# A change to a kernel

A Trainium2 kernel in raw Bass. Each change is traced through the code before it is run; then its result is given, and at the end why.

## The inputs

From the reference program:

~~~python
kernel_name = 'mk_gnn_preln_d1_gnn_r64_0b2905'
_drawn_inputs = setup_inputs
def setup_inputs(seed: int=0):
    np.random.seed(seed)
    _w = jnp.asarray
    def _rec_inputs():
        import jax
        import jax.numpy as jnp
        _gk = jax.random.key(seed)
        x = -0.000202 + 1 * jax.random.normal(jax.random.fold_in(_gk, 1), (100000, 64), jnp.float32)
        src = jax.random.randint(jax.random.fold_in(_gk, 2), (50000,), 0, 100000, jnp.int32)
        dst = jax.random.randint(jax.random.fold_in(_gk, 3), (50000,), 0, 100000, jnp.int32)
        _o = jnp.argsort(dst, stable=True)
        src = src[_o]
        dst = dst[_o]
        edge_attr_16 = 0.000196303 + 1.00016 * jax.random.normal(jax.random.fold_in(_gk, 11), (50000, 16), jnp.float32)
        return (x, src, dst, edge_attr_16)
    x, src, dst, edge_attr_16 = _rec_inputs()
    def _L0_gnn_setup():
        import jax, jax.numpy as jnp
        import numpy as np
        N, E = (100000, 25000)
        IN_DIM, OUT_DIM, EDGE_DIM, H = (64, 64, 16, 4)
        HD = OUT_DIM // H
        NEG_SLOPE = 0.2
        EPS_SOFTMAX = 1e-08
        EPS_LN = 1e-05
        key = jax.random.key(seed)
        ks = jax.random.split(key, 8)
        return {'x': jax.random.normal(ks[0], (N, IN_DIM), jnp.float32), 'edge_index': jax.random.randint(ks[1], (2, E), 0, N, jnp.int64 if jax.config.jax_enable_x64 else jnp.int32), 'edge_attr': jax.random.normal(ks[2], (E, EDGE_DIM), jnp.float32), 'W_node': jax.random.normal(ks[3], (IN_DIM, OUT_DIM), jnp.float32) / np.sqrt(IN_DIM), 'W_edge': jax.random.normal(ks[4], (EDGE_DIM, H), jnp.float32) / np.sqrt(EDGE_DIM), 'attn_src': jax.random.normal(ks[5], (H, HD), jnp.float32), 'attn_dst': jax.random.normal(ks[6], (H, HD), jnp.float32), 'ln_gamma': jnp.ones((OUT_DIM,), jnp.float32), 'ln_beta': jnp.zeros((OUT_DIM,), jnp.float32)}
    _L0_gnn_all = _L0_gnn_setup()
    _L0_gnn_in = {k: v for k, v in _L0_gnn_all.items() if k in ('W_node', 'W_edge', 'attn_src', 'attn_dst', 'ln_gamma', 'ln_beta')}
    del _L0_gnn_all
    return {'x': x, 'src': src, 'dst': dst, 'edge_attr_16': edge_attr_16, 'L0_gnn_W_node': _L0_gnn_in['W_node'], 'L0_gnn_W_edge': _L0_gnn_in['W_edge'], 'L0_gnn_attn_src': _L0_gnn_in['attn_src'], 'L0_gnn_attn_dst': _L0_gnn_in['attn_dst'], 'L0_gnn_ln_gamma': _L0_gnn_in['ln_gamma'], 'L0_gnn_ln_beta': _L0_gnn_in['ln_beta']}
def setup_inputs(seed=0):
    import zlib
    import numpy as np
    out = dict(_drawn_inputs(seed))
    spreads = {'L0_gnn_ln_gamma': (1.0, 0.2), 'L0_gnn_ln_beta': (0.0, 0.1)}
    factors = {'L0_gnn_attn_dst': 13.022, 'edge_attr_16': 2.869, 'L0_gnn_W_edge': 2.807}
    for name, (base, spread) in spreads.items():
        noise = np.random.default_rng([zlib.crc32(name.encode()), seed]).standard_normal(out[name].shape)
        drawn = base * np.exp(spread * noise) if base else spread * noise
        out[name] = jnp.asarray(drawn.astype(out[name].dtype))
    for name, factor in factors.items():
        out[name] = (out[name] * factor).astype(out[name].dtype)
    return out
~~~

## The kernel

This version passes the check below. Parts that the changes do not touch are left out, as marked.

~~~python
# ... lines 1 to 7 stand in the diff
    def enter(self, step, first, per_step):
        self.before, self.per_step = self.base + self.n, per_step
        self.base, self.n = per_step * step + (self.before - per_step * first), 0
    def leave(self, turns):
        assert self.n == self.per_step, (self.n, self.per_step)
        self.base, self.n = self.before + self.per_step * turns, 0
    def link(self, instruction):
        instruction.then_inc(self.sem, 1)
        self.n += 1
        self.engine.wait_ge(self.sem, self.base + self.n)
def wait(engine, sem, value):
    if not (isinstance(value, int) and value <= 0):
        engine.wait_ge(sem, value)
class Unit:
    def __init__(self, u, kind, idx, turn, slot, ring, half=0):
        self.u, self.kind, self.idx, self.turn = u, kind, idx, turn
        self.slot, self.ring, self.half = slot, ring, half
def gnn_layer_kernel(nc, x, src, dst, edge_attr, w_node, w_edge, attn_src, attn_dst, gamma, beta, out):
    f32, i32 = mybir.dt.float32, mybir.dt.int32
    ALU, ACT, AX = mybir.AluOpType, mybir.ActivationFunctionType, mybir.AxisListType
    P = 128
    N, F = x.shape
    E, ED = edge_attr.shape
    H = w_edge.shape[1]
    HD = F // H
    EPS_LN, EPS_SOFTMAX, NEG_SLOPE = 1e-5, 1e-8, 0.2
    U = 14
    EDGES = -(-E // (P * U)) * U
    CHUNKS = EDGES // U
    LAST_E = E - (P - 1) * EDGES
    ROWS = N // P // 2 * 2
    DC = 2 * U
    REST = ROWS - (CHUNKS - 1) * DC
    TAIL = N - P * ROWS
# ... lines 42 to 47 stand in the diff
    G = F + H
    BANK = 512
    UH = U // 2
    SQUARES = BANK + UH * G
    assert U * F <= SQUARES and SQUARES + U <= 2 * BANK and UH * G <= BANK and UH % 2 == 1
    ctx = ExitStack()
    with ctx:
        def sb(name, shape, dt=f32):
            return ctx.enter_context(nc.sbuf_tensor(name, shape, dt))
        def sem(name):
# ... lines 58 to 71 stand in the diff
        fix_f = sb("fix_f", [P, 4])
        ident = sb("ident", [P, P])
        center = sb("center", [P, P])
# ... lines 75 to 77 left out
        w_pair_edge = sb("w_pair_edge", [P, 2, 2, G])
        first_h = sb("first_h", [P, F])
        first_x = sb("first_x", [P, F])
        fix_row = sb("fix_row", [P, F])
        fix_tmp = sb("fix_tmp", [P, F])
        fix_stat = sb("fix_stat", [P, 8])
        ones_pair = sb("ones_pair", [P, 2])
# ... lines 85 to 93 stand in the diff
        xT = sb("xT", [P, 2, U * F])
        squares = sb("squares", [P, 2, U * F])
        relu = sb("relu", [P, 2, U * F])
        attn_b = relu[:, 0, 0:2 * F].rearrange("p (n f) -> p n f", n=2)
        attn_w = relu[:, 1, 0:2 * F].rearrange("p (n f) -> p n f", n=2)
        work = sb("work", [P, 2, U * F])
        var = sb("var", [P, 2, U])
        part = sb("part", [P, 2, U])
# ... lines 102 to 108 stand in the diff
        peak = sb("peak", [P, H, U + 1])
        args = sb("args", [P, 2, H, U])
        exps = sb("exps", [P, 2, H, U])
        decay4 = sb("decay4", [P, H, U + 1])
        inv = sb("inv", [P, H, U])
        mean = sb("mean", [P, U])
        peak_t = sb("peak_t", [P, H, U])
        head_add = sb("head_add", [P, G + H])
        head_sum = sb("head_sum", [P, G])
        head_peak = sb("head_peak", [P, H])
        R = G * (U + 1)
        decay = nodes[:, 0:R].rearrange("p (g k) -> p g k", g=G)
        terms = nodes[:, R:2 * R].rearrange("p (g k) -> p g k", g=G)
        sums = nodes[:, 2 * R:3 * R].rearrange("p (g k) -> p g k", g=G)
        psT = ctx.enter_context(nc.psum_tensor("psT", [P, 1024], f32))
        psC = ctx.enter_context(nc.psum_tensor("psC", [P, 1024], f32))
        psH = [ctx.enter_context(nc.psum_tensor(f"psH{r}", [P, 1024], f32)) for r in range(2)]
# ... lines 126 to 139 stand in the diff
        turned = sem("turned")
        turned_copied = sem("turned_copied")
# ... lines 142 to 157 left out
        final_done = sem("final_done")
# ... lines 159 to 172 left out
        PER_GATHER = 16 * U
        def unit1(s, i):
            if isinstance(s, int) and 6 * s + i >= UNITS:
                return unit2(0, 6 * s + i - UNITS)
            it, k = divmod(i, 3)
# ... lines 178 to 186 stand in the diff
        out_tail = out[P * ROWS:N, :].rearrange("(p j) f -> p (j f)", j=2)
        ends = relu[:, :, :].rearrange("p r c -> p (r c)")[:, 0:5 * G].rearrange("p (n g) -> p n g", n=5)
# ... lines 189 to 210 stand in the diff
            sp.dma_start(w_two[F:P, :], w_node).then_inc(weights_in, 16)
            for n, a in enumerate((attn_src, attn_dst)):
                sp.dma_start(attn_b[:, n, :], a.rearrange("h d -> (h d)").partition_broadcast(P)).then_inc(weights_in, 16)
            sp.dma_start(gamma_b[:, :], gamma.partition_broadcast(P)).then_inc(weights_in, 16)
# ... lines 215 to 233 stand in the diff
                    if t + 2 < CHUNKS - 1:
                        load_nodes(unit1(0, 3 * (t + 2) + i))
                    elif t + 2 == CHUNKS - 1:
                        base, at = DC * F, (CHUNKS - 1) * DC * F
                        if i == 1:
                            sp.dma_start(nodes[:, base:base + U * F], x_main[:, at:at + U * F]).then_inc(nodes_in[1][0], 16)
                            continue
# ... lines 241 to 246 stand in the diff
            sp.dma_start(out_main[:, at + U * F:ROWS * F],
                         done_rows[:, 1, 0:left, :].rearrange("p j f -> p (j f)")).then_inc(rows_stored[1], 16)
            sp.dma_start(out_tail, done_rows[0:PT, 1, left:left + 2, :].rearrange("p j f -> p (j f)"))\
                .then_inc(rows_stored[1], 16)
            for half in range(2):
# ... lines 252 to 350 stand in the diff
                last.then_inc(turned, 1)
            def take_mean(u):
                pe.wait_ge(turned_copied, u.u + 1)
                pe.wait_ge(relu_ready, u.u)
                for a in range(0, U * F, 512):
                    b = min(a + 512, U * F)
                    last = nc.tensor.matmul(psC[:, a:b], center[:, :], xT[:, u.ring, a:b], start=True, stop=True)
                last.then_inc(centered, 1)
            def project(u):
                pe.wait_ge(relu_ready, u.u + 1)
                pe.wait_ge(h_free, u.u + 1)
                ps = psH[u.ring]
                def edge_rows(m, first, end):
                    at = 2 * m + first
                    col = at * G if at < UH else BANK + (at - UH) * G
                    w = w_pair_edge[:, int(u.kind == "dst"), first:end].rearrange("p r g -> p (r g)")
                    nc.tensor.matmul(ps[:, col:col + (end - first) * G], relu[:, u.ring, m * P:(m + 1) * P], w,
                                     start=True, stop=True)
                for m in range(U // 2):
                    if u.kind == "node":
                        nc.tensor.matmul(ps[:, m * P:(m + 1) * P], relu[:, u.ring, m * P:(m + 1) * P],
                                         w_pair_centered[:, :], start=True, stop=True)
                    elif 2 * m + 1 == UH:
                        edge_rows(m, 0, 1)
                        edge_rows(m, 1, 2)
                    else:
                        edge_rows(m, 0, 2)
                    last = nc.tensor.matmul(ps[:, SQUARES + 2 * m:SQUARES + 2 * (m + 1)],
                                            squares[:, u.ring, m * P:(m + 1) * P], ones_pair[:, :],
                                            start=True, stop=True)
# ... lines 381 to 406 stand in the diff
            last.then_inc(ends_turned, 1)
            pe.wait_ge(totals_ready, 1)
            nc.tensor.transpose(psC[:, 0:G], totals[:, :], ident[0:G, 0:G]).then_inc(totals_turned, 1)
        @block.scalar
        def _(act):
            def copy_turned(u):
                act.wait_ge(turned, u.u + 1)
                nc.scalar.copy(xT[:, u.ring, :], psT[:, 0:U * F]).then_inc(turned_copied, 1)
            def square_and_relu(u):
                act.wait_ge(centered, u.u + 1)
                nc.scalar.square(squares[:, u.ring, :], psC[:, 0:U * F])
                nc.scalar.activation(relu[:, u.ring, :], psC[:, 0:U * F], ACT.Relu).then_inc(relu_ready, 1)
            def square_h(u):
                act.wait_ge(h_ready, u.u + 1)
                if u.kind == "node":
                    nc.scalar.square(work[:, u.ring, :], psH[u.ring][:, 0:U * F]).then_inc(h_squared, 1)
            def root(u):
                act.wait_ge(var_ready, u.u + 1)
                nc.scalar.sqrt(std[:, u.ring, :], var[:, u.ring, :]).then_inc(std_ready, 1)
# ... lines 426 to 447 left out
            def chunk(u, ahead):
                root(u)
                act.wait_ge(args_ready, u.idx + 1)
                nc.scalar.activation(exps[:, :, :, :], args[:, :, :, :], ACT.Exp).then_inc(exps_ready, 1)
                act.wait_ge(decay_ready, u.idx + 1)
# ... lines 453 to 455 left out
                nc.scalar.copy(decay[:, F:G, :], decay4[:, :, :]).then_inc(decay_long, 1)
# ... lines 457 to 459 left out
                act.wait_ge(y_centered, u.idx + 1)
                nc.scalar.square(work[:, 1, :], done_rows[:, u.slot].rearrange("p j f -> p (j f)")).then_inc(y_squared, 1)
                act.wait_ge(var2_ready, u.idx + 1)
# ... lines 463 to 465 left out
            with act.Fori(0, STEPS - 1) as s:
                for j in range(2):
                    chunk(unit2(s, j), unit2(s, j + 1))
            chunk(unit2(STEPS - 1, 0), unit2(STEPS - 1, 1))
            chunk(unit2(STEPS - 1, 1), None)
            act.wait_ge(ends_turned, 1)
            nc.scalar.copy(ends_t[:, 0:4, :].rearrange("p n q -> p (n q)"), psT[0:G, 0:512])
            nc.scalar.copy(ends_t[:, 4, :], psT[0:G, 512:512 + P]).then_inc(ends_turned, 1)
# ... lines 474 to 479 left out
        @block.vector
        def _(dve):
# ... lines 482 to 490 stand in the diff
            link(V.memset(ones_pair[:, :], 0.0))
            for r in range(2):
# ... lines 493 to 496 left out
            V.tensor_tensor(center[:, :], center[:, :], ident[:, :], ALU.add)
            dve.wait_ge(weights_in, 7 * 16)
            link(V.tensor_reduce(w_row[:, 0:1], w_two[:, :], AX.X, ALU.add))
            V.tensor_scalar(w_row[:, 1:2], w_row[:, 0:1], 1.0 / F, None, ALU.mult)
            for n in range(2):
                V.tensor_tensor(attn_w[:, n, :], w_two[:, :], attn_b[:, n, :], ALU.mult)
            link(V.memset(w_row[:, 2:3], 0.0))
            for r in range(2):
# ... lines 505 to 507 left out
                for n in range(2):
                    V.tensor_copy(w_pair_edge[lo:lo + F, n, r, 0:F], w_two[lo:lo + F, :])
                    last = V.tensor_reduce(w_pair_edge[lo:lo + F, n, r, F:G],
                                           attn_w[lo:lo + F, n, :].rearrange("p (h d) -> p h d", h=H), AX.X, ALU.add)
            last.then_inc(const_ready, 1)
# ... lines 513 to 517 left out
            dve.wait_ge(dst_in, 5 * 16)
            link(V.tensor_copy(dst_f[:, :], dst_int[:, :]))
            link(V.memset(dst_f[0:1, 0:1], -1.0))
# ... lines 521 to 527 stand in the diff
            V.tensor_tensor(head_end[:, :], head[:, 0:EDGES], head[:, 1:EDGES + 1], ALU.subtract)
            link(V.tensor_tensor(flag, flag, head[:, 0:EDGES], ALU.is_gt))
            link(V.scalar_tensor_tensor(flag, here, NONE, flag, ALU.subtract, ALU.mult))
            V.tensor_scalar(scatter_idx[:, :], flag, NONE, None, ALU.add)
            link(V.tensor_tensor(fix_f[:, 0:1], here[:, EDGES - 1:EDGES], nxt[:, EDGES - 1:EDGES], ALU.is_equal))
            link(V.tensor_tensor(fix_f[:, 1:2], fix_f[:, 0:1], head[:, EDGES - 1:EDGES], ALU.mult))
            link(V.tensor_tensor(fix_f[:, 2:3], head[:, 0:1], fix_f[:, 1:2], ALU.is_gt))
            link(V.scalar_tensor_tensor(fix_f[:, 3:4], here[:, 0:1], NONE, fix_f[:, 2:3], ALU.subtract, ALU.mult))
            V.tensor_scalar(fix_idx[:, :], fix_f[:, 3:4], NONE, None, ALU.add).then_inc(flags_ready, 1)
            def variances(u):
                dve.wait_ge(h_ready, u.u + 1)
                sq = psH[u.ring][:, SQUARES:SQUARES + U]
                if u.kind != "node":
                    V.tensor_scalar(var[:, u.ring, :], sq, 1.0 / F, EPS_LN, ALU.mult, ALU.add).then_inc(var_ready, 1)
                    return
                dve.wait_ge(h_squared, u.idx * 2 + (u.half + 1))
                V.tensor_scalar(part[:, 0, :], sq, EPS_LN / F, EPS_LN * EPS_LN, ALU.mult, ALU.add)
                link(V.tensor_reduce(part[:, 1, :], work[:, u.ring, :].rearrange("p (j f) -> p j f", f=F), AX.X, ALU.add))
                V.scalar_tensor_tensor(var[:, u.ring, :], part[:, 1, :], 1.0 / F, part[:, 0, :],
                                       ALU.mult, ALU.add).then_inc(var_ready, 1)
            def wide(ap, n=F):
                return ap.unsqueeze(2).broadcast_to([P, U, n])
            def every(ap):
                return ap.unsqueeze(1).broadcast_to([P, U, F])
            def edges_of(u):
                return psH[u.ring][:, :].rearrange("p (b c) -> p b c", b=2)[:, :, 0:UH * G]\
                    .rearrange("p b (j g) -> p b j g", g=G)
            def halves(ap):
                return ap.rearrange("p (b j) f -> p b j f", b=2)
            def wide_halves(ap, n):
                return ap.rearrange("p (b j) -> p b j", b=2).unsqueeze(3).broadcast_to([P, 2, UH, n])
            def scale(u):
                dve.wait_ge(std_ready, u.u + 1)
# ... lines 561 to 568 stand in the diff
                wait(dve, rows_stored[u.half], 16 * u.idx)
                V.tensor_tensor(done_rows[:, u.half], psH[u.ring][:, 0:U * F].rearrange("p (j f) -> p j f", f=F),
                                wide(rstd[:, u.ring, :]), ALU.mult).then_inc(h_free, 1)
            def add_residual(u):
                if u.kind == "src":
                    return
                y = done_rows[:, u.half]
                x_rows = nodes_v[:, u.slot, u.half * U:(u.half + 1) * U, :]
                dve.wait_ge(h_free, u.u + 3)
# ... lines 578 to 600 stand in the diff
                return ap.unsqueeze(2).broadcast_to([P, H, HD, U])
            def output(u, n):
                y = done_rows[:, u.slot, :, :]
# ... lines 604 to 613 stand in the diff
                dve.wait_ge(h_free, u.u + 3)
                link(V.tensor_tensor(y, y, agg, ALU.add))
                link(V.tensor_reduce(mean[:, :], y, AX.X, ALU.add))
                link(V.tensor_scalar(mean[:, :], mean[:, :], 1.0 / F, None, ALU.mult))
                V.tensor_tensor(y, y, wide(mean[:, :]), ALU.subtract).then_inc(y_centered, 1)
                dve.wait_ge(y_squared, n)
                link(V.tensor_reduce(part[:, 1, :], work[:, 1, :].rearrange("p (j f) -> p j f", f=F), AX.X, ALU.add))
                V.tensor_scalar(var[:, 1, :], part[:, 1, :], 1.0 / F, EPS_LN, ALU.mult, ALU.add).then_inc(var2_ready, 1)
                dve.wait_ge(std2_ready, n)
                link(V.reciprocal(rstd[:, 1, :], std[:, 1, :]))
# ... lines 624 to 647 stand in the diff
                                          cont4[:, :, :].rearrange("p h k -> p (h k)"),
                                          score[:, :, :].rearrange("p h k -> p (h k)"), 0.0, ALU.mult, ALU.max))
# ... lines 650 to 652 left out
                dve.wait_ge(exps_ready, u.idx + 1)
                V.tensor_tensor(decay4[:, :, 1:U + 1], exps[:, 1], cont4[:, :, 1:U + 1], ALU.mult).then_inc(decay_ready, 1)
                V.tensor_copy(terms[:, F:G, 1:U + 1], exps[:, 0])
                for h in range(H):
                    last = V.tensor_tensor(terms[:, h * HD:(h + 1) * HD, 1:U + 1],
                                           src_rows[:, at, h * HD:(h + 1) * HD].rearrange("p k d -> p d k"),
                                           exps[:, 0, h, :].unsqueeze(1).broadcast_to([P, HD, U]), ALU.mult)
                link(last)
                dve.wait_ge(decay_long, u.idx + 1)
# ... lines 662 to 674 left out
                for h in range(H):
                    last = V.tensor_tensor(agg[:, h * HD:(h + 1) * HD, :], sums[:, h * HD:(h + 1) * HD, 1:U + 1],
# ... lines 677 to 694 left out
            V.tensor_copy(ends[:, 4, :], head[:, EDGES - 1:EDGES].broadcast_to([P, G])).then_inc(ends_ready, 1)
# ... lines 696 to 712 left out
            V.tensor_tensor(totals, line[:, 9, 0:P], line[:, 10, 0:P], ALU.add).then_inc(totals_ready, 1)
# ... lines 714 to 725 left out
            V.tensor_scalar(fix_stat[:, 3:4], fix_stat[:, 2:3], 1.0 / F, EPS_LN, ALU.mult, ALU.add).then_inc(fix_var, 1)
# ... lines 727 to 730 left out
            V.tensor_tensor(fix_row[:, :], fix_row[:, :], first_x[:, :], ALU.add).then_inc(fix_done, 1)
# ... lines 732 to 748 left out
~~~

## The check

Each version is built for the chip and then run in the instruction-level simulator with its race detector on. The run must end, and the outputs must be finite and agree with the reference within bounds. A version can fail by a data race, a semaphore race, a deadlock, NaN or inf, wrong values, a read of memory that it has not written, or a refusal by the build. The simulator fills memory that was never written with NaN and refuses most reads of bytes that still belong to an earlier tile.

## Change 1, to the kernel above

~~~diff
--- before.py
+++ after.py
@@ -1,7 +1,8 @@
 import concourse.bass as bass
 from concourse import mybir
 from contextlib import ExitStack
-OWN_CHUNK = 21
+OWN_STEP = 24
+OWN_CHUNK = 19
 class Steps:
     def __init__(self, engine, sem):
         self.engine, self.sem, self.base, self.n = engine, sem, 0, 0
@@ -42,6 +43,10 @@
     PT = TAIL // 2
     assert CHUNKS % 2 == 0 and 0 < LAST_E <= EDGES and U < REST and REST + 2 <= DC and TAIL % 2 == 0
     UNITS = 3 * CHUNKS
+    SLOTS = 4
+    TURNS = CHUNKS // SLOTS
+    FULL_A = LAST_E // U
+    assert CHUNKS % SLOTS == 0 and FULL_A < CHUNKS - 2 and FULL_A % 2 == 1 and LAST_E % U
     STEPS = CHUNKS // 2
     ROWS_A = 112
     NONE = float(1 << 20)
@@ -58,14 +63,12 @@
             return ctx.enter_context(nc.semaphore(name))
         src_rows = sb("src_rows", [P, EDGES, F])
         src_score = sb("src_score", [P, EDGES, H])
-        attr = sb("attr", [P, EDGES, ED])
-        src_idx = sb("src_idx", [P, EDGES], i32)
+        row_idx = sb("row_idx", [P, 2 * EDGES], i32)
         dst_int = sb("dst_int", [P, EDGES + 2], i32)
         dst_f = sb("dst_f", [P, EDGES + 2])
         continues = sb("continues", [P, EDGES])
         head = sb("head", [P, EDGES + 1])
         head_end = sb("head_end", [P, EDGES])
-        gather_idx = sb("gather_idx", [P, EDGES], i32)
         scatter_idx = sb("scatter_idx", [P, EDGES], i32)
         flag = dst_int[:, 0:EDGES].bitcast(f32)
         fix_idx = sb("fix_idx", [P, 1], i32)
@@ -85,9 +88,10 @@
         gamma_b = sb("gamma_b", [P, F])
         beta_b = sb("beta_b", [P, F])
         wedge_b = sb("wedge_b", [P, ED, H])
-        idx_now = sb("idx_now", [P, 2, U], i32)
-        out_idx_now = sb("out_idx_now", [P, 2, U], i32)
-        gathered = sb("gathered", [P, 2, U, F])
+        idx_now = sb("idx_now", [P, SLOTS, U], i32)
+        out_idx_now = sb("out_idx_now", [P, SLOTS, U], i32)
+        gathered = sb("gathered", [P, SLOTS, U, F])
+        attr = sb("attr", [P, 2, U, ED])
         nodes = sb("nodes", [P, 2 * DC * F])
         nodes_v = nodes[:, :].rearrange("p (s j f) -> p s j f", s=2, f=F)
         done_rows = sb("done_rows", [P, 2, U, F])
@@ -102,7 +106,7 @@
         std = sb("std", [P, 2, U])
         rstd = sb("rstd", [P, 2, U])
         dscore = sb("dscore", [P, H, U])
-        escore = sb("escore", [P, H, U])
+        sscore = sb("sscore", [P, U, H])
         raw = sb("raw", [P, H, U])
         score = sb("score", [P, H, U + 1])
         cont4 = sb("cont4", [P, H, U + 1])
@@ -126,14 +130,16 @@
         weights_in = sem("weights_in")
         src_in = sem("src_in")
         dst_in = sem("dst_in")
-        attr_in = sem("attr_in")
+        attr_in = [sem(f"attr_in{s}") for s in range(2)]
+        attr_end_in = sem("attr_end_in")
         nodes_in = [[sem(f"nodes_in{s}{h}") for h in range(2)] for s in range(2)]
-        rows_gathered = [sem(f"rows_gathered{s}") for s in range(2)]
+        rows_gathered = [sem(f"rows_gathered{s}") for s in range(SLOTS)]
+        units_gathered = sem("units_gathered")
         rows_stored = [sem(f"rows_stored{s}") for s in range(2)]
-        rows_scattered = [sem(f"rows_scattered{s}") for s in range(2)]
+        rows_scattered = [sem(f"rows_scattered{s}") for s in range(SLOTS)]
         pads_set = sem("pads_set")
         idx_staged = sem("idx_staged")
-        out_idx_staged = sem("out_idx_staged")
+        scatters_begun = sem("scatters_begun")
         pool_const = sem("pool_const")
         const_ready = sem("const_ready")
         flags_ready = sem("flags_ready")
@@ -178,9 +184,8 @@
             return Unit(s * 6 + i, "node" if k else "src", s * 2 + it, s + it // 2, it % 2, i % 2, max(k - 1, 0))
         def unit2(s, j):
             return Unit(s * 2 + (UNITS + j), "dst", s * 2 + j, s + j // 2, j % 2, j % 2)
-        def partition_rows(dram, width):
-            return dram[0:(P - 1) * EDGES].rearrange("(p k) -> p k", p=P - 1) if width == 1 else \
-                dram[0:(P - 1) * EDGES, :].rearrange("(p k) d -> p k d", p=P - 1)
+        attr_main = edge_attr[0:(P - 1) * EDGES, :].rearrange("(p k) d -> p (k d)", p=P - 1)
+        attr_last = edge_attr[(P - 1) * EDGES:E, :].rearrange("k d -> (k d)")
         x_main = x[0:P * ROWS, :].rearrange("(p j) f -> p (j f)", j=ROWS)
         x_tail = x[P * ROWS:N, :].rearrange("(p j) f -> p (j f)", j=2)
         out_main = out[0:P * ROWS, :].rearrange("(p j) f -> p (j f)", j=ROWS)
@@ -189,22 +194,34 @@
         ends_t = squares[0:G, :, :].rearrange("p r c -> p (r c)")[:, 0:5 * P].rearrange("p (n q) -> p n q", n=5)
         line = xT[0:G, :, :].rearrange("p r c -> p (r c)")[:, 0:12 * (P + 1)].rearrange("p (n q) -> p n q", n=12)
         totals = line[:, 11, 0:P]
+        def gathered_rows(u):
+            return gathered[:, bass.ds(u.idx % SLOTS, 1)].rearrange("p s k f -> p (s k) f")
         def ends_ps(n):
             return psT[0:G, n * P:(n + 1) * P] if n < 4 else psT[0:G, 512:512 + P]
         @block.sync
         def _(sp):
-            def edge_parts(tile, dram, width, done):
-                full = partition_rows(dram, width)
+            def edge_parts(tile, dram, done):
+                full = dram[0:(P - 1) * EDGES].rearrange("(p k) -> p k", p=P - 1)
                 sp.dma_start(tile[0:ROWS_A], full[0:ROWS_A]).then_inc(done, 16)
                 sp.dma_start(tile[ROWS_A:P - 1], full[ROWS_A:P - 1]).then_inc(done, 16)
-                last = dram[(P - 1) * EDGES:E] if width == 1 else dram[(P - 1) * EDGES:E, :]
-                sp.dma_start(tile[P - 1:P, 0:LAST_E], last.unsqueeze(0)).then_inc(done, 16)
+                sp.dma_start(tile[P - 1:P, 0:LAST_E], dram[(P - 1) * EDGES:E].unsqueeze(0)).then_inc(done, 16)
+            def load_attr(u, last_rows):
+                to = attr[:, u.slot].rearrange("p k d -> p (k d)")
+                cols = bass.ds(u.idx * (U * ED), U * ED)
+                sp.dma_start(to[0:ROWS_A], attr_main[0:ROWS_A, cols]).then_inc(attr_in[u.slot], 16)
+                sp.dma_start(to[ROWS_A:P - 1], attr_main[ROWS_A:P - 1, cols]).then_inc(attr_in[u.slot], 16)
+                if last_rows:
+                    sp.dma_start(to[P - 1:P, 0:last_rows * ED],
+                                 attr_last[bass.ds(u.idx * (U * ED), last_rows * ED)].unsqueeze(0))\
+                        .then_inc(attr_in[u.slot], 16)
+                else:
+                    sp.sem_inc(attr_in[u.slot], 16)
             def load_nodes(u):
                 to = (2 * u.slot + u.half) * (U * F)
                 sp.dma_start(nodes[:, to:to + U * F], x_main[:, bass.ds(u.idx * (DC * F) + u.half * (U * F), U * F)])\
                     .then_inc(nodes_in[u.slot][u.half], 16)
-            sp.wait_ge(pads_set, 3)
-            edge_parts(src_idx[:, :], src, 1, src_in)
+            sp.wait_ge(pads_set, 2)
+            edge_parts(row_idx[:, 0:EDGES], src, src_in)
             for i in (1, 2, 4, 5):
                 load_nodes(unit1(0, i))
             sp.dma_start(w_two[0:F, :], w_node).then_inc(weights_in, 16)
@@ -215,19 +232,27 @@
             sp.dma_start(beta_b[:, :], beta.partition_broadcast(P)).then_inc(weights_in, 16)
             sp.dma_start(wedge_b[:, :, :].rearrange("p d h -> p (d h)"),
                          w_edge.rearrange("d h -> (d h)").partition_broadcast(P)).then_inc(weights_in, 16)
-            edge_parts(dst_int[:, 1:EDGES + 1], dst, 1, dst_in)
+            for i in (0, 3):
+                load_attr(unit1(0, i), U)
+            edge_parts(dst_int[:, 1:EDGES + 1], dst, dst_in)
             for to, at in ((dst_int[1:P, 0:1], EDGES - 1), (dst_int[0:P - 1, EDGES + 1:EDGES + 2], EDGES)):
                 step = dst[at:at + (P - 2) * EDGES + 1:EDGES]
                 sp.dma_start(to, step.unsqueeze(1), allow_slow_non_contiguous=True).then_inc(dst_in, 16)
-            edge_parts(attr[:, :, :], edge_attr, ED, attr_in)
             def store(u):
                 sp.wait_ge(rows_done, u.idx * 2 + (u.half + 1))
                 sp.dma_start(out_main[:, bass.ds(u.idx * (DC * F) + u.half * (U * F), U * F)],
                              done_rows[:, u.half].rearrange("p j f -> p (j f)")).then_inc(rows_stored[u.half], 16)
-            with sp.Fori(0, STEPS - 2) as s:
-                for i in (1, 2, 4, 5):
-                    store(unit1(s, i))
-                    load_nodes(unit1(s, i + 6))
+            def turn_over(s, last_rows):
+                for k in range(2):
+                    for i in (3 * k + 1, 3 * k + 2):
+                        store(unit1(s, i))
+                        load_nodes(unit1(s, i + 6))
+                    load_attr(unit1(s, 3 * k + 6), last_rows[k])
+            with sp.Fori(0, FULL_A // 2 - 1) as s:
+                turn_over(s, (U, U))
+            turn_over(FULL_A // 2 - 1, (U, LAST_E % U))
+            with sp.Fori(FULL_A // 2, STEPS - 2) as s:
+                turn_over(s, (0, 0))
             for t in range(CHUNKS - 4, CHUNKS - 1):
                 for i in (1, 2):
                     store(unit1(0, 3 * t + i))
@@ -241,6 +266,8 @@
                         sp.dma_start(nodes[:, base + U * F:base + REST * F], x_main[:, at + U * F:ROWS * F])\
                             .then_inc(nodes_in[1][1], 16)
                         sp.dma_start(nodes[0:PT, base + REST * F:base + (REST + 2) * F], x_tail).then_inc(nodes_in[1][1], 16)
+                if t + 2 < CHUNKS:
+                    load_attr(unit1(0, 3 * (t + 2)), 0)
             at, left = (CHUNKS - 1) * DC * F, REST - U
             store(unit1(0, UNITS - 2))
             sp.wait_ge(rows_done, 2 * CHUNKS)
@@ -252,99 +279,112 @@
                 sp.wait_ge(rows_stored[half], 16 * (CHUNKS + half))
         @block.gpsimd
         def _(pool):
-            def stage_gather(idx, u):
-                wait(pool, rows_gathered[u.slot], PER_GATHER * (u.turn + (STEPS if u.kind == "dst" else 0)))
-                nc.gpsimd.tensor_copy(idx_now[:, u.slot, :], idx[:, bass.ds(u.idx * U, U)]).then_inc(idx_staged, 1)
-            def stage_scatter(u):
-                wait(pool, rows_scattered[u.slot], PER_GATHER * u.turn)
-                nc.gpsimd.tensor_copy(out_idx_now[:, u.slot, :],
-                                      scatter_idx[:, bass.ds(u.idx * U, U)]).then_inc(out_idx_staged, 1)
-            def gather(u, prepare):
+            def group(transfer, meanwhile, place):
+                for k in range(U):
+                    if k == place:
+                        meanwhile()
+                    transfer(k)
+            def gather(slot, meanwhile, at=4):
+                group(lambda k: nc.gpsimd.indirect_dma_start(
+                    out=gathered[:, slot, k, :], out_offset=None, in_=x[:, :],
+                    in_offset=bass.IndirectOffsetOnAxis(ap=idx_now[:, slot, k:k + 1], axis=0),
+                    bounds_check=N - 1, oob_is_err=False).then_inc(rows_gathered[slot], 16), meanwhile, at)
+            def scatter(slot, place, meanwhile):
+                group(lambda k: nc.gpsimd.indirect_dma_start(
+                    out=out[:, :],
+                    out_offset=bass.IndirectOffsetOnAxis(ap=out_idx_now[:, place, k:k + 1], axis=0),
+                    in_=gathered[:, slot, k, :], in_offset=None,
+                    bounds_check=N - 1, oob_is_err=False).then_inc(rows_scattered[slot], 16), meanwhile, 4)
+            def report(turn, slot):
+                pool.wait_ge(rows_gathered[slot], (turn + 1) * PER_GATHER)
+                pool.sem_inc(units_gathered, 1)
+            def stage(now, indices, unit, first, end):
+                nc.gpsimd.tensor_copy(now[:, first:end, :].rearrange("p s k -> p (s k)"),
+                                      indices[:, bass.ds(unit * U, (end - first) * U)]).then_inc(idx_staged, 1)
                 pool.wait_ge(idx_staged, 1)
                 pool.sem_clear(idx_staged)
-                for k in range(U):
-                    if k == U - 1:
-                        prepare()
-                    nc.gpsimd.indirect_dma_start(
-                        out=gathered[:, u.slot, k, :], out_offset=None, in_=x[:, :],
-                        in_offset=bass.IndirectOffsetOnAxis(ap=idx_now[:, u.slot, k:k + 1], axis=0),
-                        bounds_check=N - 1, oob_is_err=False).then_inc(rows_gathered[u.slot], 16)
-            def scatter(u, prepare):
-                pool.wait_ge(out_idx_staged, 1)
-                pool.sem_clear(out_idx_staged)
-                for k in range(U):
-                    if k == U - 1:
-                        prepare()
-                    nc.gpsimd.indirect_dma_start(
-                        out=out[:, :],
-                        out_offset=bass.IndirectOffsetOnAxis(ap=out_idx_now[:, u.slot, k:k + 1], axis=0),
-                        in_=done_rows[:, u.slot, k, :], in_offset=None,
-                        bounds_check=N - 1, oob_is_err=False).then_inc(rows_scattered[u.slot], 16)
-            def next_src(u):
-                pool.wait_ge(turned, u.u - 5)
-                stage_gather(src_idx, u)
             pool.wait_ge(src_in, 48)
-            stage_gather(src_idx, unit1(0, 0))
-            gather(unit1(0, 0), lambda: stage_gather(src_idx, unit1(0, 3)))
+            stage(idx_now, row_idx, 0, 0, SLOTS)
+            gather(0, lambda: None)
             nc.gpsimd.memset(ident[:, :], 0.0).then_inc(pool_const, 1)
             pool.wait_ge(pool_const, 1)
             nc.gpsimd.affine_select(out=ident[:, :], in_=ident[:, :], compare_op=ALU.not_equal, fill=1.0, base=0,
                                     pattern=[[-1, P]], channel_multiplier=1).then_inc(pool_const, 1)
-            gather(unit1(0, 3), lambda: next_src(unit1(0, 6)))
-            with pool.Fori(0, STEPS - 2) as s:
-                for i in (6, 9):
-                    gather(unit1(s, i), lambda: next_src(unit1(s, i + 3)))
-            def next_dst(u):
-                pool.wait_ge(flags_ready, 1)
-                pool.wait_ge(turned, UNITS - 5 + 3 * u.slot)
-                stage_gather(gather_idx, u)
-            gather(unit1(STEPS - 1, 0), lambda: next_src(unit1(STEPS - 1, 3)))
-            gather(unit1(STEPS - 1, 3), lambda: next_dst(unit2(0, 0)))
-            gather(unit2(0, 0), lambda: next_dst(unit2(0, 1)))
-            def next_gather(u):
-                pool.wait_ge(final_done, u.idx - 1)
-                stage_gather(gather_idx, u)
-            def next_scatter(u):
-                pool.wait_ge(final_done, u.idx + 1)
-                stage_scatter(u)
-            gather(unit2(0, 1), lambda: None)
-            next_gather(unit2(0, 2))
+            for slot in range(1, SLOTS - 1):
+                gather(slot, lambda: report(0, slot - 1))
+            pool.wait_ge(flags_ready, 1)
+            def before_turn(turn):
+                pool.wait_ge(turned, 3 * SLOTS * (turn - 1) + 1)
+                report(turn - 1, SLOTS - 2)
+                stage(idx_now, row_idx, turn * SLOTS, 0, SLOTS - 1)
+            def within_turn(turn, slot):
+                pool.wait_ge(turned, 3 * SLOTS * (turn - 1) + (3 * slot + 4))
+                if slot == 0:
+                    report(turn - 1, SLOTS - 1)
+                else:
+                    report(turn, slot - 1)
+                if slot == 0:
+                    stage(idx_now, row_idx, turn * SLOTS + (SLOTS - 1), SLOTS - 1, SLOTS)
+            gather(SLOTS - 1, lambda: before_turn(1))
+            with pool.Fori(1, TURNS) as turn:
+                for slot in range(SLOTS - 1):
+                    gather(slot, lambda: within_turn(turn, slot))
+                gather(SLOTS - 1, lambda: before_turn(turn + 1))
+            for slot in range(SLOTS - 1):
+                gather(slot, lambda: within_turn(TURNS, slot))
+            gather(SLOTS - 1, lambda: report(TURNS, SLOTS - 2))
+            stage(out_idx_now, scatter_idx, 0, SLOTS - 1, SLOTS)
+            stage(out_idx_now, scatter_idx, 1, 0, SLOTS - 1)
             for half in range(2):
                 pool.wait_ge(rows_stored[half], 16 * (CHUNKS + half))
-            def gather_and_scatter(s, j):
-                gather(unit2(s, j + 2), lambda: next_scatter(unit2(s, j)))
-                scatter(unit2(s, j), lambda: next_gather(unit2(s, j + 3)))
-            for j in range(2):
-                gather_and_scatter(0, j)
-            with pool.Fori(1, STEPS - 2) as s:
-                for j in range(2):
-                    gather_and_scatter(s, j)
-            gather_and_scatter(STEPS - 2, 0)
-            gather(unit2(0, CHUNKS - 1), lambda: next_scatter(unit2(0, CHUNKS - 3)))
-            scatter(unit2(0, CHUNKS - 3), lambda: next_scatter(unit2(0, CHUNKS - 2)))
-            scatter(unit2(0, CHUNKS - 2), lambda: None)
-            next_scatter(unit2(0, CHUNKS - 1))
-            scatter(unit2(0, CHUNKS - 1), lambda: None)
+            pool.wait_ge(final_done, 1)
+            scatter(0, SLOTS - 1, lambda: None)
+            def while_scattering(turn, place):
+                pool.wait_ge(rows_scattered[place], (turn + 1) * PER_GATHER)
+                if place:
+                    report(turn + (TURNS + 1), place - 1)
+                else:
+                    report(turn + TURNS, SLOTS - 1)
+                    stage(idx_now, row_idx, turn * SLOTS + (CHUNKS + SLOTS), 0, SLOTS)
+            def while_gathering(turn, place):
+                if place == 0:
+                    stage(out_idx_now, scatter_idx, turn * SLOTS + SLOTS, SLOTS - 1, SLOTS)
+                elif place == SLOTS - 1:
+                    stage(out_idx_now, scatter_idx, turn * SLOTS + (SLOTS + 1), 0, SLOTS - 1)
+                if place < SLOTS - 1:
+                    next_finished(turn * SLOTS + (place + 2))
+            def next_finished(chunk):
+                pool.wait_ge(final_done, chunk + 1)
+                pool.sem_inc(scatters_begun, 1)
+            with pool.Fori(0, TURNS - 1) as turn:
+                for place in range(SLOTS):
+                    if place == 0:
+                        next_finished(turn * SLOTS + 1)
+                    scatter((place + 1) % SLOTS, place, lambda: while_scattering(turn, place))
+                    gather(place, lambda: while_gathering(turn, place), U - 1)
+            for place in range(SLOTS - 1):
+                pool.wait_ge(final_done, CHUNKS - SLOTS + place + 2)
+                scatter(place + 1, place, lambda: report(2 * TURNS - 1, SLOTS - 1) if place == 0 else None)
             pool.wait_ge(fix_done, 1)
             nc.gpsimd.indirect_dma_start(
                 out=out[:, :], out_offset=bass.IndirectOffsetOnAxis(ap=fix_idx[:, 0:1], axis=0),
                 in_=fix_row[:, :], in_offset=None, bounds_check=N - 1, oob_is_err=False).then_inc(fix_scattered, 16)
-            for slot in range(2):
-                pool.wait_ge(rows_scattered[slot], PER_GATHER * STEPS)
+            for slot in range(SLOTS):
+                pool.wait_ge(rows_scattered[slot], TURNS * PER_GATHER)
             pool.wait_ge(fix_scattered, 16)
         @block.tensor
         def _(pe):
-            def turn(u):
-                if u.kind == "src":
-                    pe.wait_ge(rows_gathered[u.slot], PER_GATHER * (u.turn + 1))
-                elif u.kind == "dst":
-                    pe.wait_ge(rows_gathered[u.slot], PER_GATHER * (u.turn + 1 + STEPS))
+            def turn(u, slot):
+                if u.kind != "node":
+                    pe.wait_ge(units_gathered, u.idx + (1 if u.kind == "src" else CHUNKS + 1))
                 else:
                     last = isinstance(u.idx, int) and u.u == UNITS - 1
                     pe.wait_ge(nodes_in[u.slot][u.half], 16 * (u.turn + 1 + last))
                 pe.wait_ge(turned_copied, u.u)
-                rows = gathered[:, u.slot] if u.kind != "node" else \
-                    nodes_v[:, u.slot, u.half * U:(u.half + 1) * U, :]
+                if u.kind != "node":
+                    rows = gathered[:, slot]
+                else:
+                    rows = nodes_v[:, u.slot, u.half * U:(u.half + 1) * U, :]
                 for m in range(U // 2):
                     last = nc.tensor.transpose(psT[:, m * P:(m + 1) * P],
                                                rows[:, 2 * m:2 * m + 2, :].rearrange("p j f -> p (j f)"), ident[:, :])
@@ -381,26 +421,28 @@
                 last.then_inc(h_ready, 1)
             pe.sem_inc(h_free, 2)
             pe.wait_ge(pool_const, 2)
-            turn(unit1(0, 0))
-            turn(unit1(0, 1))
+            turn(unit1(0, 0), 0)
+            turn(unit1(0, 1), None)
             pe.wait_ge(const_ready, 1)
             take_mean(unit1(0, 0))
-            with pe.Fori(0, STEPS - 1) as s:
-                for i in range(6):
-                    turn(unit1(s, i + 2))
+            with pe.Fori(0, TURNS - 1) as t:
+                for i in range(3 * SLOTS):
+                    turn(unit1(t * (SLOTS // 2), i + 2), (i + 2) // 3 % SLOTS)
+                    take_mean(unit1(t * (SLOTS // 2), i + 1))
+                    project(unit1(t * (SLOTS // 2), i))
+            for i in range(3 * SLOTS):
+                s = STEPS - SLOTS // 2
+                if i + 2 < 3 * SLOTS:
+                    turn(unit1(s, i + 2), (i + 2) // 3)
+                if i + 1 < 3 * SLOTS:
                     take_mean(unit1(s, i + 1))
-                    project(unit1(s, i))
-            for i in range(6):
-                if i < 4:
-                    turn(unit1(STEPS - 1, i + 2))
-                if i < 5:
-                    take_mean(unit1(STEPS - 1, i + 1))
-                project(unit1(STEPS - 1, i))
-            with pe.Fori(0, STEPS) as s:
-                for j in range(2):
-                    turn(unit2(s, j))
-                    take_mean(unit2(s, j))
-                    project(unit2(s, j))
+                project(unit1(s, i))
+            with pe.Fori(0, TURNS) as t:
+                for j in range(SLOTS):
+                    u = unit2(t * (SLOTS // 2), j)
+                    turn(u, j)
+                    take_mean(u)
+                    project(u)
             pe.wait_ge(ends_ready, 1)
             for n in range(5):
                 last = nc.tensor.transpose(ends_ps(n), ends[:, n, :], ident[:, :])
@@ -482,9 +524,8 @@
             V = nc.vector
             own = Steps(dve, dve_steps)
             link = own.link
-            V.memset(src_idx[96:P, :], 0).then_inc(pads_set, 1)
+            V.memset(row_idx[96:P, 0:EDGES], 0).then_inc(pads_set, 1)
             V.memset(dst_int[:, :], int(NONE)).then_inc(pads_set, 1)
-            V.memset(attr[96:P, LAST_E:, :], 0.0).then_inc(pads_set, 1)
             V.memset(center[:, :], 0.0)
             V.memset(w_pair_centered[:, :], 0.0)
             V.memset(w_pair_edge[:, :, :, :], 0.0)
@@ -521,7 +562,7 @@
             here, prev, nxt = dst_f[:, 1:EDGES + 1], dst_f[:, 0:EDGES], dst_f[:, 2:EDGES + 2]
             V.tensor_tensor(continues[:, :], here, prev, ALU.is_equal)
             V.tensor_scalar(head[:, 0:EDGES], here, dst_f[:, 0:1], None, ALU.is_equal)
-            V.tensor_scalar(gather_idx[:, :], here, float(N - 1), None, ALU.min)
+            V.tensor_scalar(row_idx[:, EDGES:2 * EDGES], here, float(N - 1), None, ALU.min)
             link(V.tensor_tensor(flag, here, nxt, ALU.not_equal))
             V.memset(continues[:, 0:1], 0.0)
             link(V.memset(head[:, EDGES:EDGES + 1], 0.0))
@@ -561,8 +602,9 @@
                 link(V.reciprocal(rstd[:, u.ring, :], std[:, u.ring, :]))
                 if u.kind == "src":
                     at = bass.ds(u.idx * U, U)
-                    V.tensor_tensor(halves(src_score[:, at, :]), edges_of(u)[:, :, :, F:G],
-                                    wide_halves(rstd[:, u.ring, :], H), ALU.mult)
+                    link(V.tensor_tensor(halves(sscore[:, :, :]), edges_of(u)[:, :, :, F:G],
+                                         wide_halves(rstd[:, u.ring, :], H), ALU.mult))
+                    V.tensor_tensor(src_score[:, at, :], src_score[:, at, :], sscore[:, :, :], ALU.add)
                     V.tensor_tensor(halves(src_rows[:, at, :]), edges_of(u)[:, :, :, 0:F],
                                     wide_halves(rstd[:, u.ring, :], F), ALU.mult).then_inc(h_free, 1)
                     return
@@ -578,23 +620,33 @@
                 link(V.tensor_tensor(y, y, every(gamma_b[:, :]), ALU.mult))
                 link(V.tensor_tensor(y, y, every(beta_b[:, :]), ALU.add))
                 V.tensor_tensor(y, y, x_rows, ALU.add).then_inc(rows_done, 1)
+            def attribute_scores(u):
+                if u.kind != "src":
+                    return
+                dve.wait_ge(attr_in[u.slot], 48 * (u.turn + 1))
+                tmp = work[:, u.ring, :].rearrange("p (k h d) -> p k h d", h=H, d=ED)
+                link(V.tensor_tensor(tmp, attr[:, u.slot].unsqueeze(2).broadcast_to([P, U, H, ED]),
+                                     wedge_b[:, :, :].rearrange("p d h -> p h d").unsqueeze(1)
+                                     .broadcast_to([P, U, H, ED]), ALU.mult))
+                link(V.tensor_reduce(src_score[:, bass.ds(u.idx * U, U), :], tmp, AX.X, ALU.add))
             def step(s, i):
                 variances(unit1(s, i))
                 add_residual(unit1(s, i - 1))
+                attribute_scores(unit1(s, i))
                 scale(unit1(s, i))
             variances(unit1(0, 0))
+            attribute_scores(unit1(0, 0))
             scale(unit1(0, 0))
             for i in range(1, 7):
                 step(0, i)
             with dve.Fori(1, STEPS - 1) as s:
-                own.enter(s, 1, 6 + 4 * 3)
+                own.enter(s, 1, OWN_STEP)
                 for i in range(1, 7):
                     step(s, i)
                 own.leave(STEPS - 2)
             for i in range(1, 6):
                 step(STEPS - 1, i)
             add_residual(unit1(STEPS - 1, 5))
-            dve.wait_ge(attr_in, 48)
             dve.wait_ge(rows_done, 2 * CHUNKS)
             link(V.memset(sums[:, :, U:U + 1], 0.0))
             def heads(ap):
@@ -604,10 +656,8 @@
                 agg = work[:, 0, :].rearrange("p (j f) -> p j f", f=F)
                 if isinstance(u.idx, int) and u.idx < 2:
                     dve.wait_ge(rows_stored[u.slot], 16 * (CHUNKS + u.slot))
-                else:
-                    dve.wait_ge(rows_scattered[u.slot], PER_GATHER * u.turn)
                 if isinstance(u.idx, int) and u.idx == 0:
-                    V.tensor_copy(first_x[:, :], gathered[:, u.slot, 0, :])
+                    V.tensor_copy(first_x[:, :], gathered[:, 0, 0, :])
                     V.tensor_scalar(first_h[:, :], edges_of(u)[:, 0, 0, 0:F], rstd[:, 0, 0:1], None, ALU.mult)
                 V.tensor_tensor(halves(y), edges_of(u)[:, :, :, 0:F], wide_halves(rstd[:, 0, :], F),
                                 ALU.mult).then_inc(h_free, 1)
@@ -624,24 +674,19 @@
                 link(V.tensor_tensor(y, y, wide(rstd[:, 1, :]), ALU.mult))
                 link(V.tensor_tensor(y, y, every(gamma_b[:, :]), ALU.mult))
                 link(V.tensor_tensor(y, y, every(beta_b[:, :]), ALU.add))
-                V.tensor_tensor(y, y, gathered[:, u.slot, :, :], ALU.add).then_inc(final_done, 1)
+                V.tensor_tensor(gathered_rows(u), y, gathered_rows(u), ALU.add).then_inc(final_done, 1)
             def chunk(u):
                 at = bass.ds(u.idx * U, U)
-                tmp = work[:, 1, :].rearrange("p (k h d) -> p k h d", h=H, d=ED)
                 V.tensor_copy(score[:, :, 0:1], peak[:, :, U:U + 1])
                 V.tensor_copy(terms[:, :, 0:1], sums[:, :, U:U + 1])
                 V.tensor_copy(cont4[:, :, 1:U + 1], continues[:, at].unsqueeze(1).broadcast_to([P, H, U]))
-                link(V.tensor_tensor(tmp, attr[:, at, :].unsqueeze(2).broadcast_to([P, U, H, ED]),
-                                     wedge_b[:, :, :].rearrange("p d h -> p h d").unsqueeze(1)
-                                     .broadcast_to([P, U, H, ED]), ALU.mult))
-                link(V.tensor_reduce(escore[:, :, :].rearrange("p h k -> p k h"), tmp, AX.X, ALU.add))
-                V.tensor_tensor(raw[:, :, :], src_score[:, at, :].rearrange("p k h -> p h k"), escore[:, :, :], ALU.add)
                 variances(u)
                 dve.wait_ge(std_ready, u.u + 1)
                 link(V.reciprocal(rstd[:, 0, :], std[:, u.ring, :]))
                 link(V.tensor_tensor(dscore[:, :, :].rearrange("p h (b j) -> p b j h", b=2),
                                      edges_of(u)[:, :, :, F:G], wide_halves(rstd[:, 0, :], H), ALU.mult))
-                link(V.tensor_tensor(raw[:, :, :], raw[:, :, :], dscore[:, :, :], ALU.add))
+                link(V.tensor_tensor(raw[:, :, :], src_score[:, at, :].rearrange("p k h -> p h k"), dscore[:, :, :],
+                                     ALU.add))
                 link(V.scalar_tensor_tensor(score[:, :, 1:U + 1], raw[:, :, :], NEG_SLOPE, raw[:, :, :],
                                             ALU.mult, ALU.max))
                 link(V.tensor_tensor_scan(peak[:, :, :].rearrange("p h k -> p (h k)"),
~~~

### Trace

1. The hunks in order.
   - Constants: `OWN_STEP = 24` is new, and `OWN_CHUNK` goes 21 to 19.
   - Shapes: `SLOTS`, `TURNS`, `FULL_A` are new.
   - Buffers: `attr` shrinks to two chunk slots. `row_idx` replaces `src_idx` and `gather_idx`. `idx_now`, `out_idx_now` and `gathered` get four slots. `sscore` replaces `escore`.
   - Semaphores: `attr_in` is split in two. `attr_end_in`, `units_gathered` and `scatters_begun` are new. `rows_gathered` and `rows_scattered` become four each. `out_idx_staged` goes.
   - Sync: attributes stream chunk by chunk, and `pads_set` is awaited at 2.
   - Pool: gather, report and scatter are rewritten.
   - Tensor: it waits `units_gathered`, with loops of 12 units and 4 units.
   - Vector: attribute scores move to pass one. The final rows go into `gathered`. The `rows_scattered` and `attr_in` waits are dropped.

2. Numbers: EDGES = 28·14 = 392, CHUNKS = 28, LAST_E = 50000 − 127·392 = 216, UNITS = 84, STEPS = 14, TURNS = 7, FULL_A = 15, remainder 6, PER_GATHER = 224. All asserts hold (28 % 4 = 0, 15 < 26, 15 odd). Space per partition: `attr` drops 25088 to 1792 bytes, `gathered` grows by 7168, the index stages by 224 in all, and `row_idx` equals the two buffers it replaces. The total falls.

3. Step counts. The old 6 + 4·3 = 18 was one reciprocal per unit plus three links per node unit. Each of the two src units (i = 3, 6) now adds the `sscore` link and two links in `attribute_scores`: 18 + 6 = 24. A chunk loses the `tmp` and `escore` links, and `raw` keeps its one link: 21 − 2 = 19. Both match the constants.

4. Attribute loads.
   - Chunks 0 and 1 come first. `sp.Fori(0, FULL_A // 2 - 1)` runs s = 0..5 and loads 2..13. `turn_over(6, (U, 6))` loads 14 full and 15 with 6 rows (15·14 + 6 = 216).
   - `Fori(7, 12)` loads 16..25. The tail t = 24, 25 loads 26 and 27. Every chunk is loaded once.
   - The last-row slice ends at 15·224 + 96 = 3456 = 216·16, in bounds.
   - Each load adds 48 to its slot: three DMAs, or two plus `sp.sem_inc(attr_in[u.slot], 16)`. Could increments of the next load meet the wait early? The next load of that slot follows `store(unit1(s, 3k+2))`, which waits `rows_done` from `add_residual`, issued after the src unit's wait and its linked read. So 48·(turn+1) has one meaning, and the overwrite of `attr` is ordered.

5. Partition 127 with the padding memset removed. Is anything read unwritten? Chunks 0 and 1 write all 14 rows of both slots there, so later partial loads leave old finite attributes. Those belong to padded edges with dst `NONE` = 1<<20, whose scatter index the bounds check drops. `here` differs from any real node, so `continues` is 0 where the padding starts, and no partition follows 127. Harmless.

6. `work[:, u.ring]` as `tmp`: 14·4·16 = 896 = U·F. Can the Scalar engine still be writing it? For u = 3 (ring 1) the earlier writer is node 1, consumed by a linked reduce in `variances`. The next writer is node 5: `project(5)` waits `h_free` ≥ 6, which is the initial 2 plus four scales, so `scale(3)` is done and `attribute_scores(3)` precedes it. For u = 0 the next writer is node 2, needing `h_free` ≥ 3, hence `scale(0)`. Closed by `pe.wait_ge(h_free, u.u + 1)`. `wedge_b` is covered by `weights_in` 7·16.

7. `src_score`: the reduce is linked, `sscore` is linked, then the sum is written in place. In pass two `raw` reads it together with the linked `dscore`. The Trainium skill says a same-engine read after a write needs a semaphore; these links provide it. The last sums of pass one are followed by many links before `chunk` reads them.

8. Pass-one gathers.
   - Slots 0..3 are staged from units 0..3. Slot 1's group reports slot 0, slot 2's reports slot 1, so `units_gathered` = 2.
   - Slot 3's group runs `before_turn(1)`: `turned` ≥ 1, report slot 2 (count 3), restage `idx_now` 0..2, whose gathers have all landed.
   - Turn 1: slot 0 starts after `turned` ≥ 1 (u = 0). `within_turn(1,0)` waits 4 (u = 3, slot 1 free), reports slot 3 (count 4) and restages slot 3. Then 7 (u = 6) and 10 (u = 9), then `before_turn(2)` waits 13 (u = 12).
   - Is 13 reachable? u = 12 needs count 5, which `within_turn(1,1)` gave.
   - Turn 6 ends waiting 73 (u = 72) and stages units 28..30, columns 392 on, after `flags_ready`. Turn 7 waits 76, 79, 82, all src units. Count becomes 31. No cycle.

9. Pass-two scatters.
   - Out indices: unit 0 in place 3, units 1..3 in places 0..2. `scatter(0, SLOTS - 1, ...)` sends chunk 0 after `final_done` ≥ 1 and both `rows_stored` waits.
   - Turn 0, place 0: `final_done` ≥ 2, scatter slot 1. Meanwhile `rows_scattered[0]` ≥ 224, report of slot 3 (count 32), stage units 32..35 when no gather is in flight, then gather slot 0 (chunk 4).
   - Place 1: `rows_scattered[1]` ≥ 224, report (8,0) = 9·224, count 33. Place 2 then asks `final_done` ≥ 5, i.e. chunk 4, which needs count 33. Reachable.
   - Place 3 scatters slot 0 with unit 4, staged after place 3's earlier use had completed through `rows_scattered[0]`.
   - Places 0..2 are restaged with units 5..7 after `rows_scattered[1..3]` were seen.

10. Last trips: turn 5 stages units 52..55, ending at column 784 = 2·392, and out units 24..27. Counts 52..55 come in the loop, and 56 in the final place 0. The final waits 26, 27, 28 need counts 54, 55, 56; each is already posted. Each slot is scattered 7 times, matching `TURNS * PER_GATHER`. `scatters_begun` has no printed waiter and only counts; `attr_end_in` is unused.

11. Tensor side: slots `(i + 2) // 3 % SLOTS` give 0 at i = 10, 11 (its src unit is i = 10, idx 4t+4). Passes t = 0..5, then s = 12 with units 72..83, so the last-node test sees an integer. Pass two gives idx 4t + j, slot j, waiting idx + 29.

12. Final write `V.tensor_tensor(gathered_rows(u), y, gathered_rows(u), ALU.add)`: the gather reached the Tensor engine through `units_gathered`, its transposes finished before `turned`, and the Vector engine is downstream of both. The operand is identical in place. A new gather waits for the scatter, which waits `final_done`. Dropping the `rows_scattered` wait is sound since `done_rows` no longer feeds a scatter; its Scalar reader is covered by `dve.wait_ge(y_squared, n)`. `first_x` is copied before slot 0 changes. `u.idx % SLOTS` on a loop value is builder behaviour that the printed lines do not settle.

13. No fault was found. The riskiest new access is the in-place final write to `gathered` against scatter and refill, closed by `pool.wait_ge(rows_scattered[place], (turn + 1) * PER_GATHER)` and `next_finished`. Forecast: the version passes, with residual doubt over the symbolic modulo and the omitted lines.

Verdict before the run: it passes the check (chance of passing: 82 in 100).

### Result

The version passed the check.

## Why change 1 passed

A near version deadlocked:

~~~text
DeadlockException: Deadlock detected!
simulate(): machine quiescent with 6 timeline(s) still parked — deadlock:
  The program has branches, so an instruction said to be still to come may never run.
  Core 0: PL is stuck at I-523 (DMACopy, kernel.py:288): it waits for descriptor-ring space: Sem111 is 0 and must be >= 448.
  Core 0: SP is stuck at I-3730 (FusedRegOps, just before kernel.py:243): rows_done (Sem136) is 12 and must be >= 13. DVE I-2927 (TensorTensor, kernel.py:613) adds 1 on each pass of its loop, and DVE is stuck in that loop at I-3776; 7 more instructions would add to it.
[cut]
~~~

From that version to this one (the hunks that bear on the fault; one other is left out):

~~~diff
--- before.py
+++ after.py
@@ -280,24 +280,22 @@
         @block.gpsimd
         def _(pool):
-            def group(transfer, meanwhile):
+            def group(transfer, meanwhile, place):
                 for k in range(U):
-                    if k == 4:
+                    if k == place:
                         meanwhile()
                     transfer(k)
-            def gather(slot, meanwhile):
+            def gather(slot, meanwhile, at=4):
                 group(lambda k: nc.gpsimd.indirect_dma_start(
                     out=gathered[:, slot, k, :], out_offset=None, in_=x[:, :],
                     in_offset=bass.IndirectOffsetOnAxis(ap=idx_now[:, slot, k:k + 1], axis=0),
-                    bounds_check=N - 1, oob_is_err=False).then_inc(rows_gathered[slot], 16), meanwhile)
+                    bounds_check=N - 1, oob_is_err=False).then_inc(rows_gathered[slot], 16), meanwhile, at)
             def scatter(slot, place, meanwhile):
-                pool.sem_clear(rows_scattered[slot])
                 group(lambda k: nc.gpsimd.indirect_dma_start(
                     out=out[:, :],
                     out_offset=bass.IndirectOffsetOnAxis(ap=out_idx_now[:, place, k:k + 1], axis=0),
                     in_=gathered[:, slot, k, :], in_offset=None,
-                    bounds_check=N - 1, oob_is_err=False).then_inc(rows_scattered[slot], 16), meanwhile)
-            def report(slot):
-                pool.wait_ge(rows_gathered[slot], PER_GATHER)
-                pool.sem_clear(rows_gathered[slot])
+                    bounds_check=N - 1, oob_is_err=False).then_inc(rows_scattered[slot], 16), meanwhile, 4)
+            def report(turn, slot):
+                pool.wait_ge(rows_gathered[slot], (turn + 1) * PER_GATHER)
                 pool.sem_inc(units_gathered, 1)
             def stage(now, indices, unit, first, end):
@@ -314,13 +312,16 @@
                                     pattern=[[-1, P]], channel_multiplier=1).then_inc(pool_const, 1)
             for slot in range(1, SLOTS - 1):
-                gather(slot, lambda: report(slot - 1))
+                gather(slot, lambda: report(0, slot - 1))
             pool.wait_ge(flags_ready, 1)
             def before_turn(turn):
                 pool.wait_ge(turned, 3 * SLOTS * (turn - 1) + 1)
-                report(SLOTS - 2)
+                report(turn - 1, SLOTS - 2)
                 stage(idx_now, row_idx, turn * SLOTS, 0, SLOTS - 1)
             def within_turn(turn, slot):
                 pool.wait_ge(turned, 3 * SLOTS * (turn - 1) + (3 * slot + 4))
-                report((slot - 1) % SLOTS)
+                if slot == 0:
+                    report(turn - 1, SLOTS - 1)
+                else:
+                    report(turn, slot - 1)
                 if slot == 0:
                     stage(idx_now, row_idx, turn * SLOTS + (SLOTS - 1), SLOTS - 1, SLOTS)
@@ -332,5 +333,5 @@
             for slot in range(SLOTS - 1):
                 gather(slot, lambda: within_turn(TURNS, slot))
-            gather(SLOTS - 1, lambda: report(SLOTS - 2))
+            gather(SLOTS - 1, lambda: report(TURNS, SLOTS - 2))
             stage(out_idx_now, scatter_idx, 0, SLOTS - 1, SLOTS)
             stage(out_idx_now, scatter_idx, 1, 0, SLOTS - 1)
@@ -340,6 +341,9 @@
             scatter(0, SLOTS - 1, lambda: None)
             def while_scattering(turn, place):
-                report((place - 1) % SLOTS)
-                if place == 0:
+                pool.wait_ge(rows_scattered[place], (turn + 1) * PER_GATHER)
+                if place:
+                    report(turn + (TURNS + 1), place - 1)
+                else:
+                    report(turn + TURNS, SLOTS - 1)
                     stage(idx_now, row_idx, turn * SLOTS + (CHUNKS + SLOTS), 0, SLOTS)
             def while_gathering(turn, place):
@@ -348,13 +352,18 @@
                 elif place == SLOTS - 1:
                     stage(out_idx_now, scatter_idx, turn * SLOTS + (SLOTS + 1), 0, SLOTS - 1)
+                if place < SLOTS - 1:
+                    next_finished(turn * SLOTS + (place + 2))
+            def next_finished(chunk):
+                pool.wait_ge(final_done, chunk + 1)
+                pool.sem_inc(scatters_begun, 1)
             with pool.Fori(0, TURNS - 1) as turn:
                 for place in range(SLOTS):
-                    pool.wait_ge(final_done, turn * SLOTS + (place + 2))
+                    if place == 0:
+                        next_finished(turn * SLOTS + 1)
                     scatter((place + 1) % SLOTS, place, lambda: while_scattering(turn, place))
-                    pool.wait_ge(rows_scattered[place], PER_GATHER)
-                    gather(place, lambda: while_gathering(turn, place))
+                    gather(place, lambda: while_gathering(turn, place), U - 1)
             for place in range(SLOTS - 1):
                 pool.wait_ge(final_done, CHUNKS - SLOTS + place + 2)
-                scatter(place + 1, place, lambda: report(SLOTS - 1) if place == 0 else None)
+                scatter(place + 1, place, lambda: report(2 * TURNS - 1, SLOTS - 1) if place == 0 else None)
             pool.wait_ge(fix_done, 1)
             nc.gpsimd.indirect_dma_start(
@@ -362,5 +371,5 @@
                 in_=fix_row[:, :], in_offset=None, bounds_check=N - 1, oob_is_err=False).then_inc(fix_scattered, 16)
             for slot in range(SLOTS):
-                pool.wait_ge(rows_scattered[slot], PER_GATHER)
+                pool.wait_ge(rows_scattered[slot], TURNS * PER_GATHER)
             pool.wait_ge(fix_scattered, 16)
         @block.tensor
~~~

The easiest break is ring space for the Pool-issued indirect DMAs. In this version `report` clears nothing: before its `sem_inc` of `units_gathered` it waits for a rising target, `pool.wait_ge(rows_gathered[slot], (turn + 1) * PER_GATHER)`. The scatters likewise wait `(turn + 1) * PER_GATHER`, and at the end `TURNS * PER_GATHER`. No transfer semaphore is ever cleared.

The near version had `pool.sem_clear(rows_gathered[slot])` in `report` and `pool.sem_clear(rows_scattered[slot])` in `scatter`. Its message says Pool's DMACopy I-523 "waits for descriptor-ring space: Sem111 is 0 and must be >= 448". 448 is 2 · 224, two groups on one semaphore, so the ring wait counts from the start of the run. A clear takes the count back to 0 and that target is missed. This ring rule comes from the message.

Sem111 is likely one of `rows_gathered`: `rows_done` stood at 12 with DVE still in a loop, which is pass one, before any scatter. SP's wait for 13 follows from the starved gathers.

The kept `sem_clear(idx_staged)` acts on a semaphore that a compute copy raises. The other moved waits, among them `next_finished`, and the gather's `U - 1` position were not run apart from the clears, so their own effect is unknown.

The trace in hindsight. The forecast was right. Steps 8 to 10 decided it: they follow the cumulative targets through 9·224 and `TURNS * PER_GATHER`, and the counts 31, 32, 33 and 56 recount correctly. The trace never asked about descriptor-ring space, the one risk the near version met, so its "No cycle" in step 8 covers only the written waits. The pass settles the doubt over `u.idx % SLOTS` for build and simulator, and the left-out lines it depended on. It settles nothing about the chip.

To carry over. When a change reuses semaphores of Pool-issued indirect DMAs over many turns, check that none is cleared while a later transfer's descriptor-ring wait still counts on its running total; rising targets avoid this.
